# A change to a kernel

A Trainium2 kernel in raw Bass. Each change is traced through the code before it is run; then its result is given, and at the end why.

## The inputs

From the reference program:

~~~python
kernel_name = 'mk_decoder_postln_d2_seqx_r4_600ef4'
~~~

The reference program's inputs, by name, type and shape:

~~~text
x: float32 [2, 1024, 256]
ctx_1024: float32 [2, 77, 256]
mask_Bx1xSxS2_ik0: int32 [2, 1, 1024, 77]
L0_attn_norm_w: float32 [4, 256]
L0_attn_norm_b: float32 [4, 256]
L0_attn_in_proj_w: float32 [4, 256, 1024]
L0_attn_conv_w: float32 [4, 512, 4]
L0_attn_conv_b: float32 [4, 512]
L0_attn_xproj_w: float32 [4, 512, 96]
L0_attn_dtproj_w: float32 [4, 64, 512]
L0_attn_dtproj_b: float32 [4, 512]
L0_attn_A_log: float32 [4, 512, 16]
L0_attn_skip_D: float32 [4, 512]
L0_attn_out_proj_w: float32 [4, 512, 256]
L0_attn_fn_w: float32 [256]
L0_attn_fn_b: float32 [256]
L0_xattn_Wq: float32 [256, 256]
L0_xattn_bq: float32 [256]
L0_xattn_Wk1: float32 [256, 256]
L0_xattn_bk1: float32 [256]
L0_xattn_Wk2: float32 [256, 256]
L0_xattn_bk2: float32 [256]
L0_xattn_Wv1: float32 [256, 256]
L0_xattn_bv1: float32 [256]
L0_xattn_Wv2: float32 [256, 256]
L0_xattn_bv2: float32 [256]
L0_xattn_Wo: float32 [256, 256]
L0_xattn_bo: float32 [256]
L0_xattn_g0: float32 [256]
L0_xattn_beta0: float32 [256]
L0_xattn_g1: float32 [256]
L0_xattn_beta1: float32 [256]
L0_ffn_ln1_scale: float32 [256]
L0_ffn_ln1_shift: float32 [256]
L0_ffn_wq: float32 [256, 256]
L0_ffn_wk: float32 [256, 256]
L0_ffn_wv: float32 [256, 256]
L0_ffn_wo: float32 [256, 256]
L0_ffn_bo: float32 [256]
L0_ffn_ln2_scale: float32 [256]
L0_ffn_ln2_shift: float32 [256]
L0_ffn_gate_w: float32 [256, 8]
L0_ffn_w1: float32 [8, 256, 512]
L0_ffn_w2: float32 [8, 256, 512]
L0_ffn_w3: float32 [8, 512, 256]
L1_attn_Wk: float32 [256, 256]
L1_attn_bk: float32 [256]
L1_attn_Wv: float32 [256, 1024]
L1_attn_bv: float32 [1024]
L1_attn_Wf: float32 [1024, 256]
L1_attn_bf: float32 [256]
L1_xattn_W_Q: float32 [256, 256]
L1_xattn_W_K: float32 [256, 256]
L1_xattn_W_V: float32 [256, 256]
L1_xattn_W_O: float32 [256, 256]
L1_ffn_w_in: float32 [1024, 256]
L1_ffn_w_out: float32 [256, 512]
L1_ffn_w1: float32 [1024, 256]
L1_ffn_w2: float32 [8, 256, 512]
L1_ffn_wg: float32 [2, 256]
L1_ffn_we: float32 [8, 256]
L1_ffn_gb: float32 [2]
L1_ffn_eb: float32 [8]
~~~

## The kernel

This version passes the check below. Parts that the changes do not touch are left out, as marked.

~~~python
from contextlib import ExitStack
import concourse.bass as bass
from concourse import mybir
F32 = mybir.dt.float32
BF16 = mybir.dt.bfloat16
I32 = mybir.dt.int32
FR = mybir.dt.float32r
ALU = mybir.AluOpType
ACT = mybir.ActivationFunctionType
AX_X = mybir.AxisListType.X
P = 128
D = 256
DC = D // P
B = 2
S = 1024
TOK = B * S
NT = TOK // P
BT = S // P
BANK = 512
# ... lines 20 to 22 left out
class Shared:
    def __init__(self, nc, ctx, ins, out):
        self.nc, self.ctx, self.ins, self.out = nc, ctx, ins, out
# ... lines 26 to 29 left out
        self.ident = self.take(None, P)
# ... lines 31 to 38 left out
        self.done = self.constants
    def norm_all(self):
        self.norm = Norm(self, "norm", NT)
        self.norm_runs = 0
        self.turn = Turn(self)
    def take(self, pattern, count, **sizes):
        view = self.arena[:, self.top:self.top + count]
        assert view.shape[1] == count, (self.top, count)
        self.top += count
        return view.rearrange(pattern, **sizes) if pattern else view
# ... lines 49 to 64 left out
    def sem(self, name):
        handle = self.nc.alloc_semaphore(name=f"phase{self.phase}_{name}")
        self.phase_sems.append(handle)
        return handle
def constants(sh):
    def pool(eng):
        eng.memset(sh.ident, 0.0).then_inc(sh.const_ready, 1)
# ... lines 72 to 75 left out
        eng.affine_select(out=sh.ident, in_=sh.ident, compare_op=ALU.not_equal, fill=1.0, base=0,
                          pattern=[[-1, P]], channel_multiplier=1).then_inc(sh.const_ready, 2)
        eng.affine_select(out=sh.ident_bf, in_=sh.ident_bf, compare_op=ALU.not_equal, fill=1.0, base=0,
                          pattern=[[-1, P]], channel_multiplier=1).then_inc(sh.const_ready, 2)
    return {"pool": pool}
class Norm:
    def __init__(self, sh, name, tiles):
        self.sh = sh
        self.tiles = tiles
        self.bn = sh.take("p (t k) -> p t k", tiles * 6, t=tiles)
        self.mv = sh.take("p (t k) -> p t k", tiles * 2, t=tiles)
        self.std = sh.take(None, tiles)
        self.rstd = sh.take(None, tiles)
        self.stats = sh.sem(name + "_stats")
        self.std_ready = sh.sem(name + "_std")
        self.normed = sh.sem(name + "_normed")
    def stats_tile(self, eng, src, t):
        eng.bn_stats(self.bn[:, t, :], src).then_inc(self.stats, 1)
    def aggregate(self, eng, rep=0):
        n = self.tiles
# ... lines 96 to 100 left out
        eng.tensor_scalar(self.std, self.mv[:, :, 1], EPS, None, ALU.add).then_inc(self.stats, 1)
    def vector(self, eng, src, dst, rep=0, wait_std=True):
        n = self.tiles
        for t in range(n):
            self.stats_tile(eng, src(t), t)
        self.aggregate(eng, rep)
        self.normalize(eng, src, dst, rep)
    def normalize(self, eng, src, dst, rep=0):
        n = self.tiles
# ... lines 110 to 112 left out
        for t in range(n):
            eng.tensor_scalar(dst(t), src(t), self.mv[:, t, 0:1], self.rstd[:, t:t + 1],
                              ALU.subtract, ALU.mult).then_inc(self.normed, 1)
    def scalar(self, eng, rep=0):
        n = self.tiles
        eng.wait_ge(self.stats, rep * (2 * n + 2) + 2 * n + 1)
        eng.activation(self.std, self.std, ACT.Sqrt).then_inc(self.std_ready, 1)
# ... lines 120 to 122 left out
class Turn:
    def __init__(self, sh):
        self.sh = sh
        self.turned, self.taken = sh.sem("turned"), sh.sem("turn_taken")
# ... lines 127 to 130 left out
    def tensor(self, eng, src, run, ready):
        for c in range(DC):
            for q in range(NT // 4):
                for t in range(4):
                    if c == 0:
                        ready(eng, 4 * q + t)
                    mm = eng.transpose(self.sh.psum[:, 4 * c + q, t * P:(t + 1) * P],
                                       src(4 * q + t, c), self.sh.ident)
                mm.then_inc(self.turned, 1)
    def scalar(self, eng, dst, run, scale=None, bias=None):
        for c in range(DC):
            for q in range(NT // 4):
                eng.wait_ge(self.turned, 8 * run + 4 * c + q + 1)
                if scale is None:
                    ins = eng.activation(dst[:, c, q * BANK:(q + 1) * BANK], self.sh.psum[:, 4 * c + q, :], ACT.Copy)
                else:
                    ins = eng.activation(dst[:, c, q * BANK:(q + 1) * BANK], self.sh.psum[:, 4 * c + q, :],
                                         ACT.Identity, bias=bias[:, c:c + 1], scale=scale[:, c:c + 1])
                ins.then_inc(self.taken, 1)
# ... lines 150 to 158 left out
    eng.matmul(dst, a[0], b[0], start=first, stop=False)
    eng.matmul(dst, a[0], b[1], start=False, stop=False)
    return eng.matmul(dst, a[1], b[0], start=False, stop=last)
def mamba(sh):
    nc, ins, ps = sh.nc, sh.ins, sh.psum
    NB, E, NS, R, KC = 4, 512, 16, 64, 4
    M = E // P
    H = S // BANK
    U = NS * M
    mark = sh.top
    w_in = sh.take("p (c n) -> p c n", DC * 2 * E, c=DC)
# ... lines 170 to 177 stand in the diff
    skip = sh.take(None, M)
    a_log = sh.take("p (m n) -> p m n", M * NS, m=M)
    a_exp = sh.take("p (m n) -> p m n", M * NS, m=M)
    a_neg = sh.take("p (m n) -> p m n", M * NS, m=M)
    skip_diag = sh.take("p (m q) -> p m q", M * P, m=M)
    PAD = KC - 1
    u_in = sh.take("p (m s) -> p m s", M * (PAD + S), m=M)
    sz = sh.take("p (m s) -> p m s", M * S, m=M)
# ... lines 186 to 188 left out
    dt_low = sh.take(None, S)
    bc = u_in[:, 0, PAD:PAD + S]
    rest = u_in[:, 1, PAD:PAD + S]
    mid0 = u_in[:, 2, PAD:PAD + S // 2].bitcast(BF16)
    parts = sh.take(None, S // 2).bitcast(BF16)
    sel = sh.take("p (n q) -> p n q", 2 * NS * P // 2, n=2 * NS).bitcast(BF16)
    decay = sh.take("p (r m s) -> p r m s", 2 * M * BANK, r=2, m=M)
# ... lines 196 to 202 stand in the diff
    carry = sh.take("p (n m) -> p n m", NS * M, n=NS)
# ... lines 204 to 211 stand in the diff
    ht_ready = sh.sem("mb_ht_ready")
    u_done, u_copied = sh.sem("mb_u_done"), sh.sem("mb_u_copied")
    z_done, z_gated = sh.sem("mb_z_done"), sh.sem("mb_z_gated")
    tapped, conv = sh.sem("mb_tapped"), sh.sem("mb_conv")
    uc_ready = sh.sem("mb_uc_ready")
    xp_done, xp_copied = sh.sem("mb_xp_done"), sh.sem("mb_xp_copied")
    dt_done, v_ready = sh.sem("mb_dt_done"), sh.sem("mb_v_ready")
    neg_ready, ey_ready, rem_ready = sh.sem("mb_neg"), sh.sem("mb_ey"), sh.sem("mb_rem")
    corr_ready, log_ready, soft_ready = sh.sem("mb_corr"), sh.sem("mb_log"), sh.sem("mb_soft")
    dt_ready, dtu_ready = sh.sem("mb_dt_ready"), sh.sem("mb_dtu_ready")
    b_spread, c_spread, b_copied = sh.sem("mb_b_spread"), sh.sem("mb_c_spread"), sh.sem("mb_b_copied")
    decay_ready, drive_ready = sh.sem("mb_decay"), sh.sem("mb_drive")
    scanned, weighted, summed = sh.sem("mb_scanned"), sh.sem("mb_weighted"), sh.sem("mb_summed")
# ... lines 225 to 244 stand in the diff
                (skip, ins["L0_attn_skip_D"][i].rearrange("(m p) -> p m", p=P)),
# ... lines 246 to 256 stand in the diff
        for part in range(3):
            eng.wait_ge(sel_ready, part + 2)
            eng.affine_select(out=sel, in_=sel, compare_op=ALU.not_equal, fill=1.0, base=-32 * part,
                              pattern=[[-1, 2 * NS], [0, P]], channel_multiplier=1).then_inc(sel_ready, 1)
        with eng.Fori(0, NB) as i:
            with eng.Fori(0, B) as b:
                k = i * B + b
                eng.wait_ge(w_loaded, (i + 1) * (16 * NW))
                eng.wait_ge(uc_ready, k * M + 1)
                for m in range(M):
                    eng.tensor_tensor(skip_diag[:, m, :], sh.ident, skip[:, m:m + 1].to_broadcast([P, P]),
# ... lines 268 to 273 left out
                for s in range(H):
                    with eng.Fori(0, NS // 2) as pair:
                        for r in range(2):
                            n = (k * H + s) * NS + pair * 2 + r
                            eng.wait_ge(b_copied, n + 1)
                            for m in range(M):
                                eng.wait_ge(scanned, n * M + m + 1)
# ... lines 281 to 297 stand in the diff
                        eng.activation(u_in[:, m, PAD + s * BANK:PAD + (s + 1) * BANK],
                                       ps[:, (m * H + s) % 8, :], ACT.Copy).then_inc(u_copied, 1)
                    eng.wait_ge(u_copied, k * (M * H) + (m + 1) * H)
                    eng.activation(uc[:, m, :], u_in[:, m, PAD:PAD + S], ACT.Identity, bias=cb[:, m:m + 1],
                                   scale=cw[:, m, PAD:PAD + 1]).then_inc(tapped, 1)
                def gate(m):
                    for s in range(H):
                        eng.wait_ge(z_done, k * (M * H) + m * H + s + 1)
                        eng.activation(sz[:, m, s * BANK:(s + 1) * BANK], ps[:, (m * H + s) % (ZM * H), :],
# ... lines 307 to 312 left out
                for m in range(M):
                    for s in range(H):
                        eng.wait_ge(dt_done, k * (M * H) + m * H + s + 1)
                        eng.activation(dt[:, m, s * BANK:(s + 1) * BANK], ps[:, (m * H + s) % 8, :],
                                       ACT.Identity, bias=dtb[:, m:m + 1]).then_inc(v_ready, 1)
# ... lines 318 to 321 left out
                for m in range(M):
                    eng.wait_ge(ey_ready, k * M + m + 1)
                    eng.activation(log_y[:, m, :], dtu[:, m, :], ACT.Ln, bias=1.0).then_inc(log_ready, 1)
# ... lines 325 to 327 left out
                for s in range(H):
                    def copy_b(n, r):
                        eng.wait_ge(b_spread, n + 1)
                        eng.wait_ge(drive_ready, (n + 1) * M)
                        eng.activation(b_sb[:, r, :], ps[:, 4 + r, :], ACT.Copy).then_inc(b_copied, 1)
                    def decays(n, state, r):
                        for m in range(M):
                            eng.wait_ge(scanned, n * M + m + 1)
                            eng.activation(decay[:, r, m, :], dt[:, m, s * BANK:(s + 1) * BANK], ACT.Exp,
                                           scale=a_neg[:, m, bass.ds(state, 1)]).then_inc(decay_ready, 1)
                    with eng.Fori(0, NS // 2) as pair:
                        for r in range(2):
# ... lines 340 to 353 stand in the diff
                        n = k * (CT * M) + m * CT + (CT - 1 - tap)
                        if tap < KC - 2:
                            eng.wait_ge(conv, n)
                        eng.scalar_tensor_tensor(out=uc[:, m, :], in0=u_in[:, m, tap:tap + S],
                                                 scalar=cw[:, m, tap:tap + 1], in1=uc[:, m, :],
                                                 op0=ALU.mult, op1=ALU.add).then_inc(conv, 1)
                eng.wait_ge(conv, k * (CT * M) + CT * M)
# ... lines 361 to 381 left out
                for m in range(M):
                    eng.wait_ge(ey_ready, k * M + m + 1)
                    eng.tensor_scalar(rem[:, m, :], dtu[:, m, :], 1.0, 1.0, ALU.add, ALU.subtract)\
                        .then_inc(rem_ready, 1)
                for m in range(M):
                    eng.wait_ge(log_ready, k * M + m + 1)
                    eng.scalar_tensor_tensor(out=dt[:, m, :], in0=dt[:, m, :], scalar=0.0, in1=log_y[:, m, :],
                                             op0=ALU.max, op1=ALU.add).then_inc(soft_ready, 1)
                for m in range(M):
                    eng.wait_ge(soft_ready, k * M + m + 1)
                    eng.wait_ge(corr_ready, k * M + m + 1)
                    eng.tensor_tensor(dt[:, m, :], dt[:, m, :], rem[:, m, :], ALU.add).then_inc(dt_ready, 1)
# ... lines 394 to 398 left out
                def state_step(s, n, state, r):
                    def scan(m):
                        eng.wait_ge(decay_ready, n * M + m + 1)
                        eng.wait_ge(drive_ready, CREDIT + n * M + m + 1)
                        first = 0.0 if s == 0 else carry[:, bass.ds(state, 1), m]
                        eng.tensor_tensor_scan(h[:, r, m, :], decay[:, r, m, :], drive[:, r, m, :], first,
                                               ALU.mult, ALU.add).then_inc(scanned, 1)
                    def weigh(m):
# ... lines 407 to 409 left out
                        eng.tensor_tensor(hc[:, r, m, :], h[:, r, m, :], ps[:, 6 + r, :], ALU.mult)\
# ... lines 411 to 416 left out
                    if s < H - 1:
                        eng.tensor_copy(carry[:, bass.ds(state, 1), :].rearrange("p o m -> p (o m)"),
                                        h[:, r, :, BANK - 1]).then_inc(carried, 1)
                for s in range(H):
                    if s > 0:
                        eng.wait_ge(carried, k * (NS * (H - 1)) + NS * s)
                        eng.memset(spare, 0.0)
                    with eng.Fori(0, NS // 2) as pair:
                        for r in range(2):
                            state_step(s, (k * H + s) * NS + pair * 2 + r, pair * 2 + r, r)
                    for m in range(M):
                        eng.wait_ge(summed, (k * H + s) * M + m + 1)
# ... lines 429 to 454 stand in the diff
                        bank = j % (ZM * H) if z else j
                        if z and m < ZM:
                            eng.wait_ge(u_copied, k * (M * H) + j + 1)
                        elif z:
                            eng.wait_ge(v_ready, k * (M * H) + bank + 1)
                        for c in range(DC):
                            mm = eng.matmul(ps[:, bank, :], w_in[:, c, z * E + m * P:z * E + (m + 1) * P],
                                            hT[:, c, s * BANK:(s + 1) * BANK], start=c == 0, stop=c == DC - 1)
# ... lines 463 to 468 left out
                for m in range(M):
                    eng.wait_ge(uc_ready, k * M + m + 1)
                    for s in range(H):
                        mm = eng.matmul(ps[0:R + 2 * NS, 6 + s, :], w_x[:, m, :], uc[:, m, s * BANK:(s + 1) * BANK],
# ... lines 473 to 487 left out
                def spread(kind, s, state, r):
                    bank = 4 + 2 * kind + r
                    eng.matmul(ps[:, bank, :], sel[0:96, kind * NS + state, :], parts[0:96, s * BANK:(s + 1) * BANK],
                               start=True, stop=True).then_inc(c_spread if kind else b_spread, 1)
                def add_state(n, r, last):
                    for m in range(M):
                        eng.wait_ge(weighted, n * M + m + 1)
                        mm = eng.matmul(ps[:, m, :], sh.ident, hc[:, r, m, :], start=False, stop=last)
                        if last:
                            mm.then_inc(summed, 1)
                for s in range(H):
                    base = (k * H + s) * NS
# ... lines 500 to 502 left out
                    if s > 0:
                        eng.wait_ge(y_gated, (k * H + s) * M)
                    for m in range(M):
                        eng.matmul(ps[:, m, :], skip_diag[:, m, :], uc[:, m, s * BANK:(s + 1) * BANK],
                                   start=True, stop=False)
                    with eng.Fori(0, NS // 2 - 1) as pair:
                        for r in range(2):
                            n = base + pair * 2 + r
                            eng.wait_ge(b_copied, n + 1)
                            spread(0, s, pair * 2 + 2 + r, r)
                            add_state(n, r, False)
# ... lines 514 to 527 stand in the diff
def mamba_out(sh):
    ins, nm = sh.ins, sh.norm
    mark = sh.top
    x0 = sh.take("p (t d) -> p t d", NT * D, t=NT)
    fw, fb = sh.take(None, D), sh.take(None, D)
    loaded, added = sh.sem("fn_loaded"), sh.sem("fn_added")
    run1, run2 = nm.use(), nm.use()
    before = sh.done
# ... lines 536 to 542 left out
    def scalar(eng):
        nm.scalar(eng, run1)
        nm.scalar(eng, run2)
    def vector(eng):
        eng.wait_ge(*before)
        nm.vector(eng, tile, tile, run1)
        eng.wait_ge(loaded, 48)
        eng.wait_ge(nm.normed, run1 * NT + NT)
        wide = [P, NT, D]
        for n, (v, op) in enumerate(((fw.unsqueeze(1).to_broadcast(wide), ALU.mult),
                                     (fb.unsqueeze(1).to_broadcast(wide), ALU.add), (x0, ALU.add))):
            if n:
                eng.wait_ge(added, n)
            eng.tensor_tensor(sh.x, sh.x, v, op).then_inc(added, 1)
        eng.wait_ge(added, 3)
        nm.vector(eng, tile, tile, run2)
    sh.done = (nm.normed, run2 * NT + NT)
    sh.top = mark
# ... lines 561 to 564 left out
GROUPS = B * NG
# ... lines 566 to 569 left out
UNITS = [(h, t, kc) for t in range(BT) for h in range(G) for kc in range(t // 4 + 1)]
class Masks:
    def __init__(self, sh):
        self.sh = sh
# ... lines 574 to 582 left out
        eng.affine_select(out=self.mask_q, in_=self.mask_q, compare_op=ALU.is_ge, fill=-1e30,
                          base=0, pattern=[[-1, P]], channel_multiplier=1).then_inc(made, 1)
        eng.affine_select(out=self.mask_k, in_=self.mask_k, compare_op=ALU.is_ge, fill=-1e30,
                          base=0, pattern=[[1, P]], channel_multiplier=-1).then_inc(made, 1)
def causal_attention(sh, name, dv, scale, v_load, out_tok):
    ps, nc = sh.psum, sh.nc
# ... lines 589 to 595 left out
    v = sh.take("p (r t h n) -> p r t h n", 2 * BT * G * VW, r=2, t=BT, h=G)
    mx = sh.take("p (k t h) -> p k t h", 2 * BT * G, k=2, t=BT)
    mr = sh.take("p (k t h) -> p k t h", 2 * BT * G, k=2, t=BT)
    mp = sh.take(None, BT * G * PARTS // 2).bitcast(BF16).rearrange("p (t h j) -> p t h j", t=BT, j=PARTS)
# ... lines 600 to 603 left out
    s = {k: sh.sem(f"{name}_{k}") for k in (
        "init", "s_done", "max_taken", "max_done", "mt_done", "mt_taken", "rows_in",
        "st_done", "exped", "av_done", "acc_taken", "turned", "recip", "scaled")}
# ... lines 607 to 627 left out
    def sync(eng, scratch, first_wait):
        def load(i, r):
            for side, (dst, which) in enumerate(((qs, Q_PARTS), (ks, K_PARTS))):
                for blk, part in enumerate(which):
                    src = scratch[side, part, bass.ds(i, 1)].rearrange("o (h d) s -> d (o h) s", h=G)
                    eng.dma_start(dst[blk * DH:(blk + 1) * DH, r], src).then_inc(stacked[r], 16)
            v_load(eng, i, v[:, r], v_in[r])
# ... lines 635 to 641 left out
        load(0, 0)
        load(1, 1)
        rows(0, 0)
        def body(i, r, more):
            if more:
                rows(i + 1, 1 - r)
            if not isinstance(i, int):
                eng.wait_ge(s["av_done"], (i + 1) * U2)
                load(i + 2, r)
# ... lines 651 to 658 left out
        for wait in start:
# ... lines 660 to 667 left out
    def take_rows(eng, i):
# ... lines 669 to 671 left out
        for c in range(2):
            eng.activation(mt[0:12, c * BANK:(c + 1) * BANK], ps[0:12, A0 + c, :], ACT.Copy)\
                .then_inc(s["mt_taken"], 1)
    def scalar(eng):
        def exponentials(i, r, more):
            for u, (qc, blocks, o) in enumerate(units2):
                eng.wait_ge(s["st_done"], i * U2 + u + 1)
                if u >= RE:
                    eng.wait_ge(s["av_done"], i * U2 + u - RE + 1)
                bank = B0 + 2 * (u % 2)
                widths = [span(qc, kt)[1] for _, kt in blocks]
                if widths[0] == widths[1]:
                    eng.activation(ex[:, u % RE, :, 0:widths[0]], ps[:, bank:bank + 2, 0:widths[0]], ACT.Exp,
                                   scale=scale).then_inc(s["exped"], 2)
                else:
                    for k, w in enumerate(widths):
                        eng.activation(ex[:, u % RE, k, 0:w], ps[:, bank + k, 0:w], ACT.Exp,
                                       scale=scale).then_inc(s["exped"], 1)
                for done in [n for n in range(OUTS) if min(last_of[n] + 2, U2 - 1) == u]:
                    take_output(i, done)
                if more and u == TURN + 1:
                    take_rows(eng, i + 1)
        def take_output(i, o):
            eng.wait_ge(s["av_done"], i * U2 + last_of[o] + 1)
            eng.activation(oa[0:OUTW, o % 2, :], ps[0:OUTW, ACC + o % 2, :], ACT.Copy).then_inc(s["acc_taken"], 1)
        take_rows(eng, 0)
        loop(eng, exponentials)
    def vector(eng):
# ... lines 700 to 717 left out
        def output(i, o):
            n = i * OUTS + o
            eng.wait_ge(s["turned"], n + 1)
# ... lines 721 to 744 left out
    def tensor(eng):
# ... lines 746 to 768 left out
        def products(i, r, u, between):
# ... lines 770 to 773 left out
            for k, (h, kt) in enumerate(blocks):
# ... lines 775 to 781 left out
        def turn_output(i, o):
            eng.wait_ge(s["acc_taken"], i * OUTS + o + 1)
            for t in range(4):
                mm = eng.transpose(ps[:, ACC + o % 2, t * OUTW:(t + 1) * OUTW], oa[0:OUTW, o % 2, t * P:(t + 1) * P],
                                   sh.ident[0:OUTW, 0:OUTW])
            mm.then_inc(s["turned"], 1)
# ... lines 788 to 790 left out
        def body(i, r, more):
# ... lines 792 to 794 left out
            for u, (qc, blocks, o) in enumerate(units2):
# ... lines 796 to 803 left out
                for k, (h, kt) in enumerate(blocks):
# ... lines 805 to 833 left out
def write_parts(sh, name, tasks, scratch, weights, hT, start):
    ps = sh.psum
# ... lines 836 to 841 left out
    def tensor(eng):
        for n, (side, m, b, w, bias) in enumerate(t for t in tasks if t[3] is not None):
            if n >= 4:
                eng.wait_ge(s["taken"], n - 3 + (N - n_proj))
            for c in range(2):
                for k in range(DC):
                    mm = eng.matmul(ps[:, 2 * (n % 4) + c, :], w[:, k, m * P:(m + 1) * P],
                                    hT[:, k, b * S + c * BANK:b * S + (c + 1) * BANK], start=k == 0, stop=k == DC - 1)
            mm.then_inc(s["projected"], 1)
    def scalar(eng):
        proj = 0
        for n, (side, m, b, w, bias) in enumerate(tasks):
            if n >= 2:
                eng.wait_ge(s["rest"], n - 1)
                eng.wait_ge(sent[n % 2], (n // 2) * 48)
            if w is not None:
                proj += 1
                eng.wait_ge(s["projected"], proj)
                src = ps[:, 2 * ((proj - 1) % 4):2 * ((proj - 1) % 4) + 2, :].rearrange("p c s -> p (c s)")
            else:
                src = hT[:, m, b * S:(b + 1) * S]
            if bias is None:
                eng.activation(st[:, n % 2, :], src, ACT.Copy).then_inc(s["taken"], 1)
            else:
                eng.activation(st[:, n % 2, :], src, ACT.Identity, bias=bias[:, m:m + 1]).then_inc(s["taken"], 1)
            eng.wait_ge(s["taken"], n + 1)
            eng.activation(part[0][:, n % 2, :], st[:, n % 2, :], ACT.Copy).then_inc(s["part0"], 1)
    def vector(eng):
        for n in range(N):
            eng.wait_ge(s["part0"], n + 1)
            if n >= 2:
                eng.wait_ge(s["part2"], n - 1)
                eng.wait_ge(sent[n % 2], (n // 2) * 48)
            eng.tensor_tensor(rest[:, n % 2, :], st[:, n % 2, :], part[0][:, n % 2, :], ALU.subtract)\
                .then_inc(s["rest"], 1)
            eng.wait_ge(s["rest"], n + 1)
            eng.tensor_copy(part[1][:, n % 2, :], rest[:, n % 2, :]).then_inc(s["part1"], 1)
# ... lines 879 to 885 left out
    def sync(eng):
        for n, (side, m, b, w, bias) in enumerate(tasks):
# ... lines 888 to 893 left out
def self_attention(sh):
    ins, nm, tn, ps = sh.ins, sh.norm, sh.turn, sh.psum
    before = sh.done
    mark = sh.top
    hT = sh.take("p (c s) -> p c s", DC * TOK, c=DC)
    v_all = sh.take("p (i t n) -> p i t n", NT * D, i=GROUPS, t=BT)
    o_tok = sh.take("p (t i n) -> p t i n", NT * D, i=GROUPS, t=BT)
# ... lines 901 to 907 left out
    o_done, x_done = sh.sem("f0_o_done"), sh.sem("f0_x_done")
    run, trun, trun2 = nm.use(), tn.use(), tn.use()
    tasks = [(side, m, b, w_all[:, side], None) for b in range(B) for m in range(2) for side in range(2)]
    inner = sh.top
    sent, wp = write_parts(sh, "f0p", tasks, scratch, w_all, hT, before)
    sh.top = inner
    def v_load(eng, i, dst, sem):
        for h in range(G):
            eng.dma_start(dst[:, :, h, 0:DH], v_all[:, bass.ds(i, 1), :, h * DH:(h + 1) * DH]
# ... lines 917 to 921 left out
    def sync(eng):
# ... lines 923 to 928 left out
        eng.dma_start(ls, feature_columns(ins["L0_ffn_ln1_scale"]), allow_slow_non_contiguous=True).then_inc(loaded, 16)
        eng.dma_start(lb, feature_columns(ins["L0_ffn_ln1_shift"]), allow_slow_non_contiguous=True).then_inc(loaded, 16)
# ... lines 931 to 939 left out
    def scalar(eng):
        nm.scalar(eng, run)
        eng.wait_ge(loaded, 16 * 8)
        tn.scalar(eng, hT, trun, scale=ls, bias=lb)
        wp["scalar"](eng)
        att["scalar"](eng)
        tn.scalar(eng, hT, trun2)
    def vector(eng):
        eng.wait_ge(*before)
        nm.vector(eng, lambda t: sh.x[:, t, :], lambda t: xn[:, t, :], run)
        wp["vector"](eng)
        for j in range(8):
            eng.wait_ge(v_done, j + 1)
            dst = v_all[:, (j // 4) * NG:(j // 4 + 1) * NG, 2 * (j % 4):2 * (j % 4) + 2, :].rearrange("p g t n -> p t g n")
            src = ps[:, j, :].rearrange("p (t g n) -> p t g n", t=2, g=NG)
            for t in range(2):
                ins_ = eng.tensor_copy(dst[:, t], src[:, t])
            ins_.then_inc(v_kept, 1)
        att["vector"](eng)
        eng.wait_ge(kept, 16)
        for j in range(NT // 2):
            eng.wait_ge(o_done, j + 1)
            tiles = sh.x[:, 2 * j:2 * j + 2, :]
            eng.tensor_tensor(tiles, tiles, ps[:, j, :].rearrange("p (t d) -> p t d", t=2), ALU.add)\
                .then_inc(x_done, 1)
    def tensor(eng):
        eng.wait_ge(*before)
        tn.tensor(eng, lambda t, c: xn[:, t, c * P:(c + 1) * P], trun, lambda e, t: e.wait_ge(nm.normed, run * NT + t + 1))
# ... lines 968 to 993 left out
    sh.done = (x_done, NT // 2)
    sh.top = mark
# ... lines 996 to 1028 left out
def experts(sh):
    ins, nm, tn, ps = sh.ins, sh.norm, sh.turn, sh.psum
    before = sh.done
# ... lines 1032 to 1034 left out
    hT = sh.take("p (c s) -> p c s", DC * TOK, c=DC)
# ... lines 1036 to 1067 left out
    def sync(eng):
        eng.wait_ge(*before)
        eng.dma_start(gw, ins["L0_ffn_gate_w"].rearrange("(c p) e -> p c e", p=P)).then_inc(s["loaded"], 16)
        eng.dma_start(ls, feature_columns(ins["L0_ffn_ln2_scale"]), allow_slow_non_contiguous=True).then_inc(s["loaded"], 16)
        eng.dma_start(lb, feature_columns(ins["L0_ffn_ln2_shift"]), allow_slow_non_contiguous=True).then_inc(s["loaded"], 16)
        eng.dma_start(acc.rearrange("p t d -> p (t d)"), sh.x_before).then_inc(acc_in, 16)
        def load(e):
            w12_raw = w_raw[:, 0:2 * DC * HID].rearrange("p (w c n) -> p w c n", w=2, c=DC)
            w3_raw = w_raw[:, 2 * DC * HID:].rearrange("p (c n) -> p c n", c=HC)
            for k in range(2):
                eng.dma_start(w12_raw[:, k], ins[("L0_ffn_w1", "L0_ffn_w2")[k]][bass.ds(e, 1)]
                              .rearrange("o (c p) n -> p (o c) n", p=P)).then_inc(w_in, 16)
            eng.dma_start(w3_raw, ins["L0_ffn_w3"][bass.ds(e, 1)].rearrange("o (c p) n -> p (o c) n", p=P))\
                .then_inc(w_in, 16)
        eng.wait_ge(tn.turned, 8 * trun + 8)
# ... lines 1083 to 1086 left out
    def scalar(eng):
        nm.scalar(eng, run)
        eng.wait_ge(s["loaded"], 48)
        tn.scalar(eng, hT, trun, scale=ls, bias=lb)
        eng.wait_ge(top.step, ratio_at)
        eng.activation(prob[:, 1], prob[:, 1], ACT.Exp).then_inc(s["ratio"], 1)
        with eng.Fori(0, EXPERTS) as e:
            for u in range(UNITS_E):
                sh.wait_apart(eng, s["ab_done"], e * UNITS_E + u + 1)
                eng.wait_ge(s["hid_made"], e * UNITS_E + u + 1)
                eng.activation(silu[:, u % 2], ps[:, 2 * (u % 2), :], ACT.Silu).then_inc(s["silued"], 1)
        nm.scalar(eng, run2)
# ... lines 1099 to 1115 left out
    def vector(eng):
# ... lines 1117 to 1131 left out
        high_part(eng, hT_parts[0], hT).then_inc(s["hT_high"], 1)
        weights_high(0, 0)
        eng.wait_ge(s["hT_high"], 1)
        low_part(eng, hT_parts[1], hT_parts[0], hT).then_inc(s["hT_low"], 1)
        eng.wait_ge(acc_in, 16)
        for t in range(NT):
            eng.tensor_tensor(acc[:, t, :], acc[:, t, :], sh.x[:, t, :], ALU.add).then_inc(s["added"], 1)
# ... lines 1139 to 1181 left out
    def tensor(eng):
        eng.wait_ge(*before)
        tn.tensor(eng, lambda t, c: xn[:, t, c * P:(c + 1) * P], trun, lambda e, t: e.wait_ge(nm.normed, run * NT + t + 1))
# ... lines 1185 to 1226 left out
    sh.done = (nm.normed, run2 * NT + NT)
    sh.top = mark
    return {"sync": sync, "pool": pool, "scalar": scalar, "vector": vector, "tensor": tensor}
CK = 77
class Context:
    HC8 = P // DH
    def __init__(self, sh):
        self.sh = sh
# ... lines 1235 to 1237 left out
        self.s = {k: sh.sem("ctx_" + k) for k in ("loaded", "turned", "ready", "heads")}
        self.ready = (self.s["ready"], 1)
    def stage(self):
        s, sh = self.s, self.sh
# ... lines 1242 to 1253 left out
        def tensor(eng):
# ... lines 1255 to 1257 left out
            for c in range(DC):
                for b in range(B):
                    at = (c * B + b) * CK
                    mm = eng.transpose(sh.psum[:, 0, at:at + CK], self.raw[0:CK, b, c * P:(c + 1) * P], sh.ident[0:CK, 0:CK])
            mm.then_inc(s["turned"], 1)
        def scalar(eng):
            eng.wait_ge(s["turned"], 1)
            eng.activation(self.rows.rearrange("p c s -> p (c s)"), sh.psum[:, 0, 0:DC * B * CK], ACT.Copy).then_inc(s["ready"], 1)
        self.before = sh.done
        sh.done = self.ready
        return {"sync": sync, "pool": pool, "tensor": tensor, "scalar": scalar}
def query_softmax_attention(sh):
    ins, nm, tn, ps, cx = sh.ins, sh.norm, sh.turn, sh.psum, sh.context
    before = sh.done
    mark = sh.top
    hT = sh.take("p (c s) -> p c s", DC * TOK, c=DC)
# ... lines 1274 to 1294 left out
    def sync(eng):
# ... lines 1296 to 1298 left out
        for n, dst in rows.items():
            eng.dma_start(dst[0:1, :], ins["L0_xattn_" + n].rearrange("(o d) -> o d", o=1)).then_inc(s["loaded"], 16)
        for n, dst in cols.items():
            eng.dma_start(dst, feature_columns(ins["L0_xattn_" + n]), allow_slow_non_contiguous=True).then_inc(s["loaded"], 16)
        for n, dst in affine.items():
            eng.dma_start(dst, on_all_partitions(ins["L0_xattn_" + n])).then_inc(s["loaded"], 16)
    def scalar(eng):
# ... lines 1306 to 1317 left out
        for u, (b, h, j) in enumerate(UNITS_X):
# ... lines 1319 to 1324 left out
            if u % PER_B == PER_B - 1:
                eng.wait_ge(s["av_done"], u + 1)
                for n in range(4):
                    eng.activation(o[:, b * BT + 2 * n:b * BT + 2 * n + 2, :].rearrange("p t d -> p (t d)"), ps[:, 4 + n, :],
                                   ACT.Copy).then_inc(s["o_taken"], 1)
# ... lines 1330 to 1336 left out
    def vector(eng):
# ... lines 1338 to 1376 left out
        eng.wait_ge(nm.normed, (runs[0] + 1) * NT)
# ... lines 1378 to 1384 left out
        eng.wait_ge(nm.normed, (runs[1] + 1) * NT)
# ... lines 1386 to 1462 left out
    sh.done = (nm.normed, runs[2] * NT + NT)
    sh.top = mark
    return {"sync": sync, "scalar": scalar, "vector": vector, "tensor": tensor}
def masked_cross_attention(sh):
    ins, nm, tn, ps, cx = sh.ins, sh.norm, sh.turn, sh.psum, sh.context
    before = sh.done
    mark = sh.top
    hT = sh.take("p (c s) -> p c s", DC * TOK, c=DC)
# ... lines 1471 to 1494 left out
    def tiles(eng, body):
# ... lines 1496 to 1500 left out
    def scalar(eng):
        tn.scalar(eng, hT, t1)
        for m in range(DC):
            eng.wait_ge(s["proj"], m + 1)
            eng.activation(kT[:, m, :], ps[:, m, 0:B * CK], ACT.Copy).then_inc(s["moved"], 1)
        def take_q(t, r):
            sh.wait_apart(eng, s["q_done"], t + 1)
            eng.activation(qT[:, r].rearrange("p c s -> p (c s)"), ps[:, 7, 0:DC * P], ACT.Copy, scale=0.25).then_inc(s["q_moved"], 1)
        def take_turned(t, half):
            sh.wait_apart(eng, s["turned"], t * 2 + half + 1)
            eng.activation(pT[0:CK, half].rearrange("p h s -> p (h s)"), ps[0:CK, 4:6, :].rearrange("p b s -> p (b s)"),
                           ACT.Copy).then_inc(s["taken"], 1)
        def exponentials(t, r):
            sh.wait_apart(eng, s["less"], t + 1)
            eng.activation(sc[:, r], sc[:, r], ACT.Exp).then_inc(s["exped"], 1)
        take_q(0, 0)
        exponentials(0, 0)
        def body(t, r, more):
            if more:
                take_q(t + 1, 1 - r)
            take_turned(t, 0)
            take_turned(t, 1)
            if more:
                exponentials(t + 1, 1 - r)
        tiles(eng, body)
        tn.scalar(eng, hT, t2)
        nm.scalar(eng, run)
    def vector(eng):
# ... lines 1529 to 1544 left out
        def scores(t, r):
            sh.wait_apart(eng, s["s_done"], t + 1)
            quarters = [P, 4, 4, CK]
            eng.tensor_tensor(sc[:, r].rearrange("p (a h) k -> p a h k", a=4),
                              ps[:, 0:4, 0:4 * CK].rearrange("p a (h k) -> p a h k", h=4),
                              mask[:, bass.ds(t, 1), :].unsqueeze(1).to_broadcast(quarters), ALU.add).then_inc(s["masked"], 1)
# ... lines 1551 to 1572 left out
        for j in range(NT // 2):
            eng.wait_ge(s["o_done"], j + 1)
            pair = sh.x[:, 2 * j:2 * j + 2, :]
            eng.tensor_tensor(pair, pair, ps[:, j, :].rearrange("p (t d) -> p t d", t=2), ALU.add).then_inc(s["x_done"], 1)
        eng.wait_ge(s["x_done"], NT // 2)
        nm.vector(eng, lambda t: sh.x[:, t, :], lambda t: sh.x[:, t, :], run)
    def tensor(eng):
# ... lines 1580 to 1611 left out
        def turn(t, r, half):
            if half == 0:
                eng.wait_ge(s["exped"], t + 1)
            if half:
                eng.wait_ge(s["taken"], t * 2 + 1)
            for h in range(8):
                mm = eng.transpose(ps[0:CK, 4 + h // 4, (h % 4) * P:(h % 4 + 1) * P], sc[:, r, 8 * half + h, :], sh.ident)
            mm.then_inc(s["turned"], 1)
# ... lines 1620 to 1655 left out
    sh.done = (nm.normed, run * NT + NT)
    sh.top = mark
    return {"sync": sync, "scalar": scalar, "vector": vector, "tensor": tensor}
def gelu_attention(sh):
    ins, nm, tn, ps = sh.ins, sh.norm, sh.turn, sh.psum
    before = sh.done
# ... lines 1662 to 1668 left out
    hT = early[:, 0:DC * TOK].rearrange("p (c s) -> p c s", c=DC)
    at = DC * TOK
# ... lines 1671 to 1686 left out
    o_turned, o_done, x_done, gelu_done = (sh.sem("l1_" + k) for k in ("o_turned", "o_done", "x_done", "gelu_done"))
# ... lines 1688 to 1691 left out
    sh.top = inner
# ... lines 1693 to 1700 left out
    sh.top = inner
# ... lines 1702 to 1704 left out
    def sync(eng):
# ... lines 1706 to 1708 left out
        eng.dma_start(bk, feature_columns(ins["L1_attn_bk"]), allow_slow_non_contiguous=True).then_inc(loaded, 16)
# ... lines 1710 to 1727 left out
    def scalar(eng):
        tn.scalar(eng, hT, trun)
        eng.wait_ge(tn.taken, 8 * trun + 8)
        eng.wait_ge(loaded, 64)
        wp["scalar"](eng)
        att["scalar"](eng)
        for t in range(NT):
            eng.wait_ge(o_turned, t + 1)
            if t >= 2:
                eng.wait_ge(o_done, t - 1)
            eng.activation(oT[:, t % 2].rearrange("p f s -> p (f s)"),
                           ps[:, 2 * (t % 2):2 * (t % 2) + 2, :].rearrange("p b s -> p (b s)"), ACT.Gelu).then_inc(gelu_done, 1)
        nm.scalar(eng, run)
    def vector(eng):
        wp["vector"](eng)
        for j in range(2 * NT):
            t, half = j // 2, j % 2
            eng.wait_ge(v_done, j + 1)
            if t >= 4:
                eng.wait_ge(v_sent[t % 4], 16 * (t // 4))
            cols = slice(half * BANK, (half + 1) * BANK)
            eng.tensor_tensor(v_out[:, t % 4, cols], ps[:, j % 8, :], bv[:, cols], ALU.add).then_inc(v_kept, 1)
        for sem in v_sent:
            eng.wait_ge(sem, 16 * NT // 4)
        att["vector"](eng)
        for t in range(NT):
            eng.wait_ge(o_done, t + 1)
            tile = sh.x[:, t, :]
            eng.scalar_tensor_tensor(tile, tile, 2.0, ps[:, 4 + t % 2, 0:D], ALU.mult, ALU.add).then_inc(x_done, 1)
        eng.wait_ge(x_done, NT)
        nm.vector(eng, lambda t: sh.x[:, t, :], lambda t: sh.x[:, t, :], run)
    def tensor(eng):
# ... lines 1760 to 1777 left out
        def turn(t):
            if t >= 2:
                eng.wait_ge(gelu_done, t - 1)
            for f in range(FC):
                src = o_tok[:, t % BT, (t // BT) * NG + f // 2, (f % 2) * P:(f % 2 + 1) * P]
                mm = eng.transpose(ps[:, 2 * (t % 2) + f // 4, (f % 4) * P:(f % 4 + 1) * P], src, sh.ident)
            mm.then_inc(o_turned, 1)
        turn(0)
        eng.wait_ge(wf_in, 32)
        for t in range(NT):
# ... lines 1788 to 1790 left out
            if t >= 2:
                eng.wait_ge(x_done, t - 1)
# ... lines 1793 to 1796 left out
    sh.done = (nm.normed, run * NT + NT)
    sh.top = mark
    return {"sync": sync, "pool": pool, "scalar": scalar, "vector": vector, "tensor": tensor}
def routed_ffn(sh):
    ins, nm, tn, ps = sh.ins, sh.norm, sh.turn, sh.psum
    before = sh.done
# ... lines 1803 to 1805 left out
    hT = sh.take("p (c s) -> p c s", DC * TOK, c=DC)
# ... lines 1807 to 1816 left out
    def hid_at(u):
        i, c, m = u // (CH * HC), u // HC % CH, u % HC
        at = c if i else 2 + c % 2
        return [v[:, m, at * BANK:(at + 1) * BANK] for v in hid]
    gw = sh.take("p (c e) -> p c e", DC * LG, c=DC)
    bias = sh.take(None, 12)
# ... lines 1823 to 1845 left out
    def sync(eng):
        eng.wait_ge(*before)
        for k, (name, n) in enumerate((("wg", GP), ("we", EXPERTS))):
            eng.dma_start(gw[:, :, k * GP:k * GP + n], ins["L1_ffn_" + name].rearrange("(c p) e -> p c e", p=P),
                          allow_slow_non_contiguous=True).then_inc(s["loaded"], 16)
        for k, (name, n) in enumerate((("gb", GP), ("eb", EXPERTS))):
            eng.dma_start(bias[0:1, k * GP:k * GP + n], ins["L1_ffn_" + name].rearrange("(o e) -> o e", o=1)).then_inc(s["loaded"], 16)
# ... lines 1853 to 1862 left out
    def scalar(eng):
        tn.scalar(eng, hT, trun)
        eng.wait_ge(top.step, exp_at)
        eng.activation(ex, ex, ACT.Exp).then_inc(s["exped"], 1)
        eng.activation(gp, gp, ACT.Exp).then_inc(s["exped"], 1)
        for u in range(UNITS_L):
            eng.wait_ge(s["ab_done"], u + 1)
            eng.wait_ge(s["hid_made"], u + 1)
            eng.activation(silu[:, u % 2], ps[:, 2 * (u % 2), :], ACT.Silu).then_inc(s["silued"], 1)
        nm.scalar(eng, run)
# ... lines 1873 to 1887 left out
    def vector(eng):
# ... lines 1889 to 1895 left out
        high_part(eng, hT_parts[0], hT).then_inc(s["high"], 1)
        eng.wait_ge(s["high"], 5)
        low_part(eng, hT_parts[1], hT_parts[0], hT).then_inc(s["high"], 1)
# ... lines 1899 to 1935 left out
        def add_shared(c):
            eng.wait_ge(s["o_done"], c + 1)
            for t in range(4):
                n = 4 * c + t
                eng.tensor_tensor(sh.x[:, n, :], sh.x[:, n, :], out(c, t), ALU.add).then_inc(s["added"], 1)
# ... lines 1941 to 1961 left out
        def body(e, r):
            for c in range(CH):
# ... lines 1964 to 1967 left out
                for t in range(4):
                    n = 4 * c + t
                    eng.scalar_tensor_tensor(sh.x[:, n, :], out(c, t), wt[:, n, bass.ds(e, 1)], sh.x[:, n, :],
                                             ALU.mult, ALU.add).then_inc(s["added"], 1)
# ... lines 1972 to 2022 left out
    sh.done = (nm.normed, run * NT + NT)
    sh.top = mark
# ... lines 2025 to 2029 left out
    sh.masks = Masks(sh)
    return {"pool": sh.masks.pool}
def context_rows(sh):
    sh.context = Context(sh)
# ... lines 2034 to 2072 left out
        sh = Shared(nc, ctx, ins, out)
# ... lines 2074 to 2097 left out
    arrays, ins = {}, {}
# ... lines 2099 to 2103 left out
        ins[name] = nc.dram_tensor(name, list(a.shape), _mybir.dt.from_np(a.dtype), kind="ExternalInput").ap()
# ... lines 2105 to 2109 left out
~~~

## The check

Each version is built for the chip and then run in the instruction-level simulator with its race detector on. The run must end, and the outputs must be finite and agree with the reference within bounds. A version can fail by a data race, a semaphore race, a deadlock, NaN or inf, wrong values, a read of memory that it has not written, or a refusal by the build. The simulator fills memory that was never written with NaN and refuses most reads of bytes that still belong to an earlier tile. The race detector takes semaphore waits and drains, with what follows from them, as order. Queue order serves between TensorE's matmuls and transposes, except in the row-tile case below; on another engine it does not order a compute instruction's write after an earlier compute instruction's read, whatever the distance. It also counts as data races, when nothing orders them, two engines on one PSUM bank and 32-partition quadrant, reads included; two matmuls from different row tiles of one tiling mode into one bank and quadrant; and two Pool instructions in which different Q7 cores both read or both write the same 16 partitions, the cores being counted from each operand's start partition. A wait on an engine's compute instruction covers its earlier compute instructions. Most reads of SBUF or PSUM bytes last written under another tensor's name are refused, padding included.

## Change 1, to the kernel above

~~~diff
--- before.py
+++ after.py
@@ -170,8 +170,9 @@
     w_x = sh.take("p (m n) -> p m n", M * (R + 2 * NS), m=M)
     w_dt = sh.take(None, E)
     w_out = sh.take("p (m n) -> p m n", M * D, m=M)
-    n_w = sh.take(None, DC)
-    n_b = sh.take(None, DC)
+    n_w = sh.take("p (i c) -> p i c", (NB + 1) * DC, i=NB + 1)
+    n_b = sh.take("p (i c) -> p i c", (NB + 1) * DC, i=NB + 1)
+    n_now = sh.take("p (k c) -> p k c", 2 * DC, k=2)
     cw = sh.take("p (m k) -> p m k", M * KC, m=M)
     cb = sh.take(None, M)
     dtb = sh.take(None, M)
@@ -196,7 +197,9 @@
     drive = sh.take("p (r m s) -> p r m s", 2 * M * BANK, r=2, m=M)
     h = sh.take("p (r m s) -> p r m s", 2 * M * BANK, r=2, m=M)
     hc = sh.take("p (r m s) -> p r m s", 2 * M * BANK, r=2, m=M)
-    hn = hc[:, 0].rearrange("p m s -> p (m s)").rearrange("p (t d) -> p t d", t=BT)
+    def hn(t):
+        at = PAD + t % (BT // 2) * D
+        return u_in[:, t // (BT // 2), at:at + D]
     hT = hc[:, 1].rearrange("p m s -> p (m s)").rearrange("p (c s) -> p c s", c=DC)
     b_sb = sh.take("p (r s) -> p r s", 2 * BANK, r=2)
     spare = sh.take(None, 1)
@@ -204,8 +207,8 @@
     log_y = drive.rearrange("p r m s -> p (r m s)").rearrange("p (m s) -> p m s", m=M)
     rem = decay.rearrange("p r m s -> p (r m s)").rearrange("p (m s) -> p m s", m=M)
     norm = Norm(sh, "mb_norm", BT)
-    x_loaded = sh.sem("mb_x_loaded")
-    w_loaded = sh.sem("mb_w_loaded")
+    x_loaded, n_loaded, n_picked = sh.sem("mb_x_loaded"), sh.sem("mb_n_loaded"), sh.sem("mb_n_picked")
+    w_loaded, w_out_loaded = sh.sem("mb_w_loaded"), sh.sem("mb_w_out_loaded")
     sel_ready = sh.sem("mb_sel_ready")
     diag_ready, a_exped, a_ready = sh.sem("mb_diag_ready"), sh.sem("mb_a_exped"), sh.sem("mb_a_ready")
     turned = sh.sem("mb_turned")
@@ -225,20 +228,21 @@
     y_gated = sh.sem("mb_y_gated")
     o_done, x_done = sh.sem("mb_o_done"), sh.sem("mb_x_done")
     carried = sh.sem("mb_carried")
-    NW = 11
+    NW = 8
+    PASSES = NB * B
     CT = KC - 1
     ZM = 3
     CREDIT = 2 * M
     def sync(eng):
         eng.dma_start(sh.x, ins["x"].rearrange("b (t p) d -> p (b t) d", p=P)).then_inc(x_loaded, 16)
+        for dst, name in ((n_w, "norm_w"), (n_b, "norm_b")):
+            eng.dma_start(dst[:, 0:NB], ins["L0_attn_" + name].rearrange("i (c p) -> p i c", p=P),
+                          allow_slow_non_contiguous=True).then_inc(n_loaded, 16)
         def load(i):
             for dst, src in (
                 (w_in, ins["L0_attn_in_proj_w"][i].rearrange("(c p) n -> p c n", p=P)),
                 (w_x, ins["L0_attn_xproj_w"][i].rearrange("(m p) n -> p m n", p=P)),
                 (w_dt[0:R, :], ins["L0_attn_dtproj_w"][i]),
-                (w_out, ins["L0_attn_out_proj_w"][i].rearrange("(m p) n -> p m n", p=P)),
-                (n_w, ins["L0_attn_norm_w"][i].rearrange("(c p) -> p c", p=P)),
-                (n_b, ins["L0_attn_norm_b"][i].rearrange("(c p) -> p c", p=P)),
                 (cw, ins["L0_attn_conv_w"][i].rearrange("(m p) k -> p m k", p=P)),
                 (cb, ins["L0_attn_conv_b"][i].rearrange("(m p) -> p m", p=P)),
                 (dtb, ins["L0_attn_dtproj_b"][i].rearrange("(m p) -> p m", p=P)),
@@ -246,11 +250,18 @@
                 (a_log, ins["L0_attn_A_log"][i].rearrange("(m p) n -> p m n", p=P)),
             ):
                 eng.dma_start(dst, src, allow_slow_non_contiguous=True).then_inc(w_loaded, 16)
+        def load_out(i):
+            eng.dma_start(w_out, ins["L0_attn_out_proj_w"][i].rearrange("(m p) n -> p m n", p=P)).then_inc(w_out_loaded, 16)
         load(0)
+        load_out(0)
         with eng.Fori(0, NB - 1) as i:
+            eng.wait_ge(decay_ready, i * (B * H * NS * M) + ((B - 1) * H * NS * M + 1))
+            load(i + 1)
             eng.wait_ge(x_done, (i + 1) * (B * BT // 2))
-            load(i + 1)
+            load_out(i + 1)
     def pool(eng):
+        eng.memset(n_w[:, NB], 0.0).then_inc(n_loaded, 1)
+        eng.memset(n_b[:, NB], 0.0).then_inc(n_loaded, 1)
         eng.memset(u_in[:, :, 0:PAD], 0.0).then_inc(sel_ready, 1)
         eng.memset(b_sb[:, 0, 0:1], 0.0).then_inc(drive_ready, CREDIT)
         eng.memset(sel, 0.0).then_inc(sel_ready, 1)
@@ -281,17 +292,23 @@
                                 eng.tensor_tensor(drive[:, r, m, :], dtu[:, m, s * BANK:(s + 1) * BANK],
                                                   b_sb[:, r, :], ALU.mult).then_inc(drive_ready, 1)
     def scalar(eng):
+        def normalized_rows(k, i):
+            norm.scalar(eng, k)
+            for j, of_all in enumerate((n_w, n_b)):
+                eng.activation(n_now[:, j], of_all[:, bass.ds(i, 1), :].rearrange("p o c -> p (o c)"), ACT.Copy)\
+                    .then_inc(n_picked, 1)
+            eng.wait_ge(n_picked, k * 2 + 2)
+            for c in range(DC):
+                for s in range(H):
+                    eng.wait_ge(turned, k * (DC * H) + c * H + s + 1)
+                    eng.activation(hT[:, c, s * BANK:(s + 1) * BANK], ps[:, 4 + c * H + s, :], ACT.Identity,
+                                   bias=n_now[:, 1, c:c + 1], scale=n_now[:, 0, c:c + 1]).then_inc(ht_ready, 1)
+        eng.wait_ge(n_loaded, 34)
+        normalized_rows(0, 0)
         with eng.Fori(0, NB) as i:
             with eng.Fori(0, B) as b:
                 k = i * B + b
-                norm.scalar(eng, k)
-                for c in range(DC):
-                    for s in range(H):
-                        eng.wait_ge(turned, k * (DC * H) + c * H + s + 1)
-                        if c == 0 and s == 0:
-                            eng.wait_ge(w_loaded, (i + 1) * (16 * NW))
-                        eng.activation(hT[:, c, s * BANK:(s + 1) * BANK], ps[:, c * H + s, :], ACT.Identity,
-                                       bias=n_b[:, c:c + 1], scale=n_w[:, c:c + 1]).then_inc(ht_ready, 1)
+                eng.wait_ge(w_loaded, (i + 1) * (16 * NW))
                 for m in range(M):
                     for s in range(H):
                         eng.wait_ge(u_done, k * (M * H) + m * H + s + 1)
@@ -340,14 +357,15 @@
                             n = (k * H + s) * NS + pair * 2 + r
                             copy_b(n, r)
                             decays(n, pair * 2 + r, r)
+                normalized_rows(k + 1, i + b)
     def vector(eng):
         eng.memset(carry[:, 0, :], 0.0).then_inc(scanned, CREDIT)
         eng.wait_ge(x_loaded, 16)
         eng.wait_ge(sel_ready, 1)
+        norm.vector(eng, lambda t: sh.x[:, t, :], hn, 0)
         with eng.Fori(0, NB) as i:
             with eng.Fori(0, B) as b:
                 k = i * B + b
-                norm.vector(eng, lambda t: sh.x[:, b * BT + t, :], lambda t: hn[:, t, :], k)
                 for m in range(M):
                     eng.wait_ge(tapped, k * M + m + 1)
                     for tap in range(KC - 2, -1, -1):
@@ -429,26 +447,31 @@
                         cols = slice(s * BANK, (s + 1) * BANK)
                         eng.tensor_tensor(sz[:, m, cols], ps[:, m, :], sz[:, m, cols], ALU.mult)\
                             .then_inc(y_gated, 1)
+                norm.vector(eng, lambda t: sh.x[:, bass.ds(BT - b * BT + t, 1), :].rearrange("p o d -> p (o d)"),
+                            hn, k + 1)
                 for j in range(BT // 2):
                     eng.wait_ge(o_done, k * (BT // 2) + j + 1)
                     tiles = sh.x[:, bass.ds(b * BT + 2 * j, 2), :]
-                    eng.tensor_tensor(tiles, tiles, ps[:, 4 + j, :].rearrange("p (t d) -> p t d", t=2), ALU.add)\
+                    eng.tensor_tensor(tiles, tiles, ps[:, j, :].rearrange("p (t d) -> p t d", t=2), ALU.add)\
                         .then_inc(x_done, 1)
     def tensor(eng):
         eng.wait_ge(*sh.constants)
         eng.wait_ge(sel_ready, 5)
+        def turn(k):
+            for c in range(DC):
+                for s in range(H):
+                    for t in range(BT // H):
+                        if c == 0:
+                            eng.wait_ge(norm.normed, k * BT + s * (BT // H) + t + 1)
+                        mm = eng.transpose(ps[:, 4 + c * H + s, t * P:(t + 1) * P],
+                                           hn(s * (BT // H) + t)[:, c * P:(c + 1) * P], sh.ident)
+                    mm.then_inc(turned, 1)
+        turn(0)
         with eng.Fori(0, NB) as i:
             with eng.Fori(0, B) as b:
                 k = i * B + b
-                for c in range(DC):
-                    for s in range(H):
-                        for t in range(BT // H):
-                            if c == 0:
-                                eng.wait_ge(norm.normed, k * BT + s * (BT // H) + t + 1)
-                            mm = eng.transpose(ps[:, c * H + s, t * P:(t + 1) * P],
-                                               hn[:, s * (BT // H) + t, c * P:(c + 1) * P], sh.ident)
-                        mm.then_inc(turned, 1)
                 eng.wait_ge(ht_ready, k * (DC * H) + DC * H)
+                eng.wait_ge(w_loaded, (i + 1) * (16 * NW))
                 def in_projection(z, m):
                     for s in range(H):
                         j = m * H + s
@@ -514,14 +537,19 @@
                             spread(1, s, pair * 2 + 2 + r, r)
                     for r in range(2):
                         add_state(base + NS - 2 + r, r, r == 1)
+                eng.wait_ge(w_out_loaded, (i + 1) * 16)
+                eng.wait_ge(y_gated, (k + 1) * (H * M))
                 for t in range(BT):
-                    if t % (BT // H) == 0:
-                        eng.wait_ge(y_gated, (k * H + t // (BT // H) + 1) * M)
                     for m in range(M):
-                        mm = eng.matmul(ps[:, 4 + t // 2, (t % 2) * D:(t % 2 + 1) * D], sz[:, m, t * P:(t + 1) * P],
+                        mm = eng.matmul(ps[:, t // 2, (t % 2) * D:(t % 2 + 1) * D], sz[:, m, t * P:(t + 1) * P],
                                         w_out[:, m, :], start=m == 0, stop=m == M - 1)
                     if t % 2:
                         mm.then_inc(o_done, 1)
+                    if t == BT // 2 + 1:
+                        eng.wait_ge(b_copied, (k + 1) * (H * NS))
+                        turn(k + 1)
+                eng.wait_ge(x_done, (k + 1) * (BT // 2))
+        eng.wait_ge(ht_ready, (PASSES + 1) * (DC * H))
     sh.done = (x_done, NB * B * BT // 2)
     sh.top = mark
     return {"sync": sync, "pool": pool, "scalar": scalar, "vector": vector, "tensor": tensor}
~~~

### Trace

1. Hunks in order.
- `n_w`, `n_b` become `[P, 5, 2]`; `n_now` `[P, 2, 2]` is new. That is 20 more columns.
- `hn` moves from `hc[:, 0]` to rows 0 and 1 of `u_in`, past the pad.
- New semaphores are `n_loaded`, `n_picked` and `w_out_loaded`. `NW` goes from 11 to 8.
- Sync loads the norm rows once. It loads the next layer's weights on `decay_ready` and `w_out` on `x_done`. Pool zeroes row `NB`.
- Scalar gets `normalized_rows`, called once before the loops and at each pass end.
- Vector normalizes run k+1 before adding pass k's output, which is now read from banks 0-3.
- Tensor gets `turn` into banks 4-7, placed inside the output projection, plus `x_done` and final `ht_ready` waits.

2. Counts. `load` now holds w_in, w_x, w_dt, cw, cb, dtb, skip and a_log: 8 DMAs, which is `NW`. Layer i needs 128(i+1). `n_loaded` gets 16+16+1+1=34, and `n_loaded >= 34` needs every increment. The Trainium skill's DMA page asks for a dedicated semaphore that is 0 at its first DMA use. The Pool increments depart from that, but only the full total is awaited, so no partial set can meet the wait. The memsets touch row 4 and the DMAs rows 0-3, so they are disjoint.

3. Row choice. `normalized_rows(k + 1, i + b)`: at i=0, b=0, run 1 takes row 0. At i=0, b=1, run 2 takes row 1. At i=3, b=1, run 8 takes row 4, which Pool wrote with zeros. `n_picked` reaches 2(k+1) before the hT activations read `n_now`. Overwriting `n_now` for run k+1 follows the earlier activations through ht_ready, tensor and `u_done`.

4. Is the early weight load safe? Per layer `decay_ready` rises by 2·2·16·4=256, and the threshold is 256i+129, the first decay of pass 2i+1. For i=0 that is 129, and for i=2 it is 641. Scalar has by then finished its cw, cb and dtb reads. Vector's cw reads end at `conv`, ahead of `uc_ready`, the x projection and dt. Tensor's in, x and dt projections precede the first spread where the printed order shows it, and `copy_b` waits `b_spread` before the decay.

5. Does Pool still read `skip` then? Pool builds `skip_diag` after `uc_ready`. Lines 394 to 398 and 325 to 327, where `a_neg` is made and awaited, are left out. `a_neg` must be ready before the decays, and a wait on a later Pool instruction would cover `skip_diag`. The printed lines show no violation.

6. Can old `w_loaded` waits meet new increments? Tensor's wait of pass 2i+1 precedes its spreads, and scalar's precedes its decays, so both pass before load(i+1) is issued. `w_out_loaded` of layer i is awaited before the output matmuls. The `x_done` threshold 8(i+1) follows both batches' adds, so `w_out` has been read in full.

7. Is `u_in` free for `hn`? `hn(t)` covers columns 3 to 1026 of rows 0 and 1: hn(0) starts at 3, and hn(7) is row 1 at 771, ending at 1027 exclusive. The pad is untouched. `bc` and `rest` alias those rows and feed `parts` before the spreads, while vector writes `hn` after the last gate. Scalar overwrites row 0 in pass k+1 only after `u_done`, which tensor posts after the transposes. The alias holds.

8. Is x right for run k+1? `BT - b*BT + t` gives 8+t at b=0 and t at b=1, the next pass's batch. At k=0 it is batch 1, still original. At k=1 it is batch 0, updated by pass 0. That update is ordered by tensor's end wait `x_done >= 4(k+1)`, then `u_done`, scalar and `tapped` back to vector. The adds of pass k touch the other batch. At k=7 vector reads tiles 0-7 while adding tiles 8-15.

9. PSUM banks. `y_gated >= 8(k+1)` frees banks 0-3 before the output projection. At t=5, `b_copied >= 32(k+1)` frees banks 4 and 5, and the `weighted` waits in `add_state` free 6 and 7. Vector reads bank j after `o_done` j+1 while tensor writes another bank. Scalar reads bank 4+2c+s only after that bank's four transposes. The PSUM page's bank × quadrant rule is respected. Next-pass projections wait for both `ht_ready` and `x_done`, covering banks 4-7 and 0-3.

10. Is hT free? It lies in `hc[:, 1]`, which `add_state` reads. `turned` for run k+1 comes after the last `add_state` on tensor, where the TensorE page gives in-order matmul completion, so the activation writes later.

11. Deadlock? At t=5 tensor waits for `normed` of run k+1. Vector needs only `std_ready`, and scalar reaches `norm.scalar(k + 1)` after its decays, which depend on spreads already issued. Vector's adds come after the norm and need tensor's t=7, which comes after `turn`. No cycle. For k=0 `turn(0)` follows the constants and vector's prologue.

12. Phase end. Runs total 9, so `ht_ready` ends at 36, which tensor awaits. `sh.done` stays `x_done` at 32. Does that cover scalar's last reads of `n_now`? Not by itself: the last add follows the transposes but not the hT activations. `x0` in `mamba_out` starts at the same mark and is 4096 columns wide. `n_now` sits at 2048+384+512+1024+20=3988 through 3991, inside it. A DMA gated only on `x_done` would race there. Sync's lines 536 to 542, and the phase joining code in 49 to 64 and 2074 to 2097, are left out. A join that includes tensor's queue would carry the new `ht_ready >= 36` wait. The printed lines do not settle whether one exists.

13. Operands are legal: Scalar copies SBUF rows with a register offset, and biases are `[P, 1]`. The Pool operations avoid PSUM. Space grows by 80 bytes per partition.

14. Weighing. Inside the loops every moved buffer is closed. The riskiest access there, the transposes into banks 4-7 during the output projection, is closed by `eng.wait_ge(b_copied, (k + 1) * (H * NS))` and the `weighted` waits. The remaining exposure is the surplus ninth hT pass against the next phase's `x0`, which the final tensor wait appears placed to close. The forecast is a pass, with a data race at the phase boundary as the main alternative.

Verdict before the run: it passes the check (chance of passing: 66 in 100).

### Result

The version failed with a data race.

~~~text
RaceCondition: Single-core race (core 0)
WRITE(arena0) without proper synchronization with prior op READ(arena0) which is Activation instruction #1666, but this WRITE is only synchronized with Activation instructions through #1665. The current op is SDMA packets on HWDGE queue of SP (qSPDynamicHW) engines 0,1,2,3,4,5,6,7,8,9,10,11,12,13,14,15 (#39 on engine 0).
Prior Instruction I-739 : ACT Activation out=[dt.float32@arena0_set+4148:[[48000, 128], [1, 2]]] in=[dt.float32@arena0_set:R[Activation_tmp_737][[48000, 128], [1, 2]], 0, 1, 0] func=ActivationFunctionType.Copy  update:S[phase0_mb_n_picked]++1
Current Instruction I-119 :  SP DMACopy wait:S[phase0_mb_x_done]>=32 out=[dt.float32@arena0_set+160:[[48000, 128], [256, 16], [1, 256]]] in=[dt.float32@x_set:[[256, 128], [32768, 16], [1, 256]]] queue=qSPDynamicHW mode=Copy oob_is_err=True cce_op=AluOpType.bypass single_packet=False ant_dge_precooked=True  update:S[phase0_fn_loaded]+=16
~~~

## Trying a fix

Step 12 found it. I-119 loads `x0` over columns 160 to 4255 after only `x_done >= 32`; I-739, the copy into `n_now` at 4148, reads a norm row inside that range. `x_done` follows run 8's Sqrt, not its copies. Vector's last add must also follow `ht_ready`.

~~~diff
--- before.py
+++ after.py
@@ -452,4 +452,6 @@
                 for j in range(BT // 2):
                     eng.wait_ge(o_done, k * (BT // 2) + j + 1)
+                    if j == BT // 2 - 1:
+                        eng.wait_ge(ht_ready, (k + 2) * (DC * H))
                     tiles = sh.x[:, bass.ds(b * BT + 2 * j, 2), :]
                     eng.tensor_tensor(tiles, tiles, ps[:, j, :].rearrange("p (t d) -> p t d", t=2), ALU.add)\
~~~

Before pass k's last add, vector now waits for all 4(k+2) `ht_ready` increments; at k=7 that is 36, so `x_done` 32 covers the row copies and the reads of `n_now`. Those activations need vector's norm and tensor's transposes, never these adds, so no cycle appears. `sh.done` still covers the adds, and no space is added. The remaining risk is a later fault hidden by this race, in phases that the run had not reached. Chance of passing: 88 in 100.

The patched version passed the check.

The run confirms that the vector wait closes the reported race and that the cycle and later fault weighed in the forecast do not show; the patched version was not run on a chip. The patch is a cure. It gives up the overlap of the last add with the remaining hT activations in each pass, though only k=7 needs the order, and `load_out` waits for that add. The prefetches stay.

## Why change 1 failed

The deciding rule is the checker's: only waits, drains and what follows from them order one queue against another. Before the change, each pass's hT activations preceded `ht_ready`, tensor's projections and so the final adds. The Trainium skill's architecture overview calls unsynchronised access to one memory a real hazard. On a chip, a write to `n_now` that landed after the load of `x0` would corrupt `x0`; the simulator run does not show whether the timing there ever allows it.

The trace in hindsight. Step 12 found the overlap and the missing order, then let it go: "A join that includes tensor's queue would carry the new `ht_ready >= 36` wait." Step 14 turned that possibility into "appears placed to close". The printed `sh.done = (x_done, NB * B * BT // 2)`, taken up by `before = sh.done`, hands over only the adds. Tensor's final wait has no increment after it that SP's load of `x0` waits for, so it gives that load nothing. The patched version leaves `sh.done` alone and puts the missing order in front of the last add.

Step 12 also looked only at `n_now`. The five rows of `n_w`, at relative columns 3968 to 3977, and those of `n_b`, at 3978 to 3987, also lie inside `x0`. The reported access is a read of this kind: I-739 writes `n_now[:, 0]`, so it reads a row of `n_w`, which for the surplus run is row 4, at relative columns 3976 and 3977.

Step 11 misstated the adds: only the fourth needs t=7. The first three need t=1, 3 and 5, all posted before `turn`; the absence of a cycle still holds.

To carry over. When work for the next iteration is prefetched at a loop's end, follow the surplus last run to the semaphore value that the next phase actually waits on. A final wait on an engine that then posts nothing does not protect memory reused by another queue.
